# A change to a kernel

A Trainium2 kernel in raw Bass for eight cores. Each change is traced through the code before it is run; then its result is given, and at the end why.

## The inputs

The reference program's inputs, by name, type and shape, before any split over the cores:

~~~text
x: float32 [2, 2048, 512]
ctx_1024: float32 [2, 77, 512]
mask_BxS2_if1: int32 [2, 77]
L0_attn_W_q: float32 [512, 512]
L0_attn_W_k: float32 [512, 512]
L0_attn_W_v: float32 [512, 512]
L0_xattn_Wq: float32 [512, 512]
L0_xattn_Wk: float32 [512, 512]
L0_xattn_Wv: float32 [512, 512]
L0_xattn_Wo: float32 [512, 512]
L0_ffn_w1: float32 [2048, 512]
L0_ffn_b1: float32 [2048]
L0_ffn_w2: float32 [512, 2048]
L0_ffn_b2: float32 [512]
L1_attn_W_q: float32 [512, 512]
L1_attn_W_k: float32 [512, 512]
L1_attn_W_v: float32 [512, 512]
L1_attn_W_o: float32 [512, 512]
L1_attn_beta_param: float32 [16]
L1_xattn_w_sim: float32 [1536]
L1_xattn_b_sim: float32 [1]
L1_xattn_W_qv: float32 [2048, 512]
L1_xattn_b_qv: float32 [512]
L1_ffn_ln_scale: float32 [512]
L1_ffn_ln_bias: float32 [512]
L1_ffn_attn_w: float32 [512, 512]
L1_ffn_attn_b: float32 [512]
L1_ffn_gate_w: float32 [8, 512]
L1_ffn_w1: float32 [8, 512, 2048]
L1_ffn_b1: float32 [8, 2048]
L1_ffn_w2: float32 [8, 2048, 512]
L1_ffn_b2: float32 [8, 512]
L1_ffn_next_w: float32 [512, 512]
L1_ffn_next_b: float32 [512]
~~~

## The kernel

This version passes the check below. Parts that the changes do not touch are left out, as marked.

~~~python
from contextlib import ExitStack
import concourse.bass as bass
from concourse import mybir
F32 = mybir.dt.float32
BF16 = mybir.dt.bfloat16
I32 = mybir.dt.int32
ALU = mybir.AluOpType
ACT = mybir.ActivationFunctionType
AX_X = mybir.AxisListType.X
P = 128
B = 2
CORES = 8
PARTS = CORES // B
S = 2048
D = 512
DC = D // P
TB = S // P
OWN = TB // PARTS
LN_EPS = 1e-5
K = 77
H = 16
DK = D // H
HC = P // DK
NEG = -1e30
CONTEXT_AT = 5
F = 4 * D
# ... lines 27 to 30 left out
def run_stages(eng, stages, n=TB):
    for i in range(n + max(lag for lag, _ in stages)):
        for lag, stage in stages:
            if 0 <= i - lag < n:
                stage(i - lag, (i - lag) % 2)
def reached(eng, sem, t, k=1, per=1):
    eng.wait_ge(sem, t * per + k)
def freed(eng, sem, t, k=1, per=1, back=2, n=TB):
    t = min(t - back, n - 1)
    if t >= 0:
        eng.wait_ge(sem, t * per + k)
# ... lines 42 to 47 left out
class Phase:
# ... lines 49 to 52 left out
    def sb(self, name, shape, dt=F32):
        return self.ctx.enter_context(self.nc.sbuf_tensor(f"{self.name}_{name}", shape, dt))
    def banks(self, n=8):
        return self.ctx.enter_context(self.nc.psum_tensor(f"{self.name}_banks", [P, n, 512], F32))
# ... lines 57 to 63 left out
def l0_attention(nc, d, x, own, store, q_hat, gf, x0, ffn, ffn_raw, ffn_in, ident, ones, minus_half, consts):
    with ExitStack() as ctx:
        ph = Phase(nc, ctx, "a0")
# ... lines 67 to 92 left out
        ps = ph.banks()
        psT, psG = ps[:, 0], ps[:, 7]
# ... lines 95 to 116 left out
        block = ctx.enter_context(nc.Block())
# ... lines 118 to 141 left out
        def _(pool):
            nc.gpsimd.memset(acc, 0.0).then_inc(acc_zero, 1)
            nc.gpsimd.memset(x0.keys[:], 0.0).then_inc(keys_zero, 1)
# ... lines 145 to 173 left out
        def _(dve):
            def normalise(t, p):
# ... lines 176 to 217 left out
        def _(act):
            for j in range(3):
                act.dma_start(w[:, j], d["w_a0"][:, j]).then_inc(w_in[j], 16)
            def high_weights(t, p):
                for j in ((0,), (1, 2))[t] if t < 2 else ():
                    act.wait_ge(w_in[j], 16)
                    nc.scalar.copy(wh[:, j], w[:, j]).then_inc(wh_ready, 1)
            def high_x(t, p):
                reached(act, xnT_psum, t)
                freed(act, proj, t, 3, 3)
                nc.scalar.copy(xh[:, p].rearrange("p c t -> p (c t)"), psT).then_inc(xh_ready, 1)
            def square_sums(t, p):
# ... lines 230 to 238 left out
                nc.scalar.copy(v_sb[:, p, :], psV(p)).then_inc(act_qkv, 1)
            def context(t, p):
                if t == CONTEXT_AT:
                    act.wait_ge(k_psum, 1)
                    act.wait_ge(keys_zero, 1)
                    for g in range(HC):
                        r = slice(g * DK, (g + 1) * DK)
                        nc.scalar.activation(x0.keys[r, :, g * K:(g + 1) * K],
                                             psG[r, 0:DC * K].rearrange("p (j k) -> p j k", j=DC),
                                             ACT.Copy, scale=float(DK) ** -0.5).then_inc(k_kept, 1)
                if t == CONTEXT_AT + 1:
                    act.wait_ge(v_psum, 1)
                    nc.scalar.copy(x0.values[:].rearrange("k h n -> k (h n)"), psG[0:K]).then_inc(v_kept, 1)
                for n, (raw, arrived) in enumerate(((wq_raw, x0_in[0]), (wo_raw, x0_in[3]))):
                    if t == CONTEXT_AT + 2 + n:
                        act.wait_ge(arrived, 16)
                        nc.scalar.copy(x0.wh[:, n], raw).then_inc(wqo_high, 1)
            run_stages(act, [(1, high_x), (0, high_weights), (2, square_sums), (2, context)])
        @block.tensor
        def _(pe):
# ... lines 259 to 277 left out
            def context(t, p):
# ... lines 279 to 286 left out
                if t == CONTEXT_AT + 1:
                    pe.wait_ge(x0_in[2], 16)
                    pe.wait_ge(k_kept, HC)
# ... lines 290 to 299 left out
        self.keys = ph.sb("keys", [P, DC, HC * K])
        self.values = ph.sb("values", [K, H, DK])
# ... lines 302 to 313 left out
def l0_cross_attention(nc, d, x, q_hat, gf, x0, ffn, ident, identb, ones, minus_half, eps, consts):
    with ExitStack() as ctx:
        ph = Phase(nc, ctx, "x0")
# ... lines 317 to 321 left out
        qT = ph.sb("qT", [P, 2, DC, P])
# ... lines 323 to 329 left out
        inv = ph.sb("inv", [P, 2, H])
        pT = ph.sb("pT", [K, 2, HC, P])
        ah = ph.sb("ah", [P, 2, DC, P], BF16)
        al = ph.sb("al", [P, 2, DC, P], BF16)
        sums = ph.sb("sums", [P, 2, 4])
# ... lines 335 to 342 left out
        ps = ph.banks()
        psT, psQ, psV, psY = ps[:, 0], ps[:, 1], ps[:, 6], ps[:, 7]
        psS = lambda j: ps[:, 2 + j % 2, 0:HC * K].rearrange("t (n k) -> t n k", n=HC)
        psW = psY[:, 0:2]
        psP = lambda g: ps[0:K, 4 + g % 2]
# ... lines 348 to 359 left out
        block = ctx.enter_context(nc.Block())
# ... lines 361 to 388 left out
        def _(dve):
            def statistics(t, p):
# ... lines 391 to 399 left out
            def normalise(t, p):
# ... lines 401 to 404 left out
            def low_xn(t, p):
# ... lines 406 to 409 left out
            def tops(chunks):
                def stage(t, p):
                    for j in chunks:
                        reached(dve, scores, t, j + 1, DC)
                        freed(dve, exp_ready, t, j + 1, DC)
                        nc.vector.tensor_reduce(ntop[:, p, j * HC:(j + 1) * HC], psS(j), AX_X, ALU.max,
                                                negate=True).then_inc(top_ready, 1)
                return stage
            def divide(half):
                def stage(t, p):
                    heads = slice(half * H // 2, (half + 1) * H // 2)
                    reached(dve, exp_ready, t, 2 * half + 2, DC)
                    nc.vector.reciprocal(inv[:, p, heads], total[:, p, heads]).then_inc(inv_ready, 1)
# ... lines 423 to 427 left out
            def low_a(t, p):
# ... lines 429 to 432 left out
            def residual(t, p):
                reached(dve, y_psum, t)
                nc.vector.tensor_tensor(x[:, t], psY, x[:, t], ALU.add).then_inc(x_added, 1)
            def weight_means(t, p):
                if t == MEAN_AT - 1:
                    dve.wait_ge(summed, FFN_CHUNKS)
                    nc.vector.tensor_reduce(sum1[:], sums[:], AX_X, ALU.add).then_inc(sum_ready, 1)
                if t == MEAN_AT:
                    dve.wait_ge(sum_psum, 1)
                    nc.vector.tensor_scalar(mean[:], psW, 1.0 / (D * F), 1e-5, ALU.mult, ALU.max).then_inc(mean_ready, 1)
# ... lines 443 to 494 left out
        def _(act):
            def keep_qT(t, p):
                reached(act, qT_psum, t)
                freed(act, scores, t, DC, DC)
                nc.scalar.copy(qT[:, p].rearrange(flat), psQ).then_inc(qT_ready, 1)
            def exponentials(chunks):
# ... lines 501 to 511 left out
            def high_xn(t, p):
                reached(act, xnT_psum, t)
                freed(act, qT_psum, t)
                nc.scalar.copy(xh[:, p].rearrange(flat), psT).then_inc(xh_ready, 1)
            def keep_pT(chunks):
                def stage(t, p):
                    for g in chunks:
# ... lines 519 to 523 left out
                        nc.scalar.copy(pT[:, g % 2].rearrange("k n t -> k (n t)"), psP(g)).then_inc(pT_ready, 1)
                return stage
            def high_a(t, p):
                reached(act, attnT_psum, t)
                freed(act, y_psum, t)
                nc.scalar.copy(ah[:, p].rearrange(flat), psV).then_inc(ah_ready, 1)
            def weight_sums(t, p):
                for u in range(2 * t, min(2 * t + 2, FFN_CHUNKS)):
# ... lines 532 to 534 left out
                    nc.scalar.activation(ffn.ternary(0), ffn.raw(u), ACT.Abs,
                                         accum_out=sums[:, u // 4, u % 4:u % 4 + 1]).then_inc(summed, 1)
# ... lines 537 to 542 left out
        def _(pe):
            def turn_xn(t, p):
# ... lines 545 to 558 left out
            def queries(t, p):
# ... lines 560 to 608 left out
            def weight_sum(t, p):
                if t == MEAN_AT:
                    pe.wait_ge(sum_ready, 1)
                    pe.wait_ge(x_added, MEAN_AT - 4)
# ... lines 613 to 618 left out
        self.first = ph.sb("first", [P, 2, F], BF16)
# ... lines 620 to 633 left out
def l0_ffn(nc, d, x, ffn, inf, attn_in, ident, identb, ones, minus_half, eps, consts):
    with ExitStack() as ctx:
        ph = Phase(nc, ctx, "f0")
# ... lines 637 to 639 left out
        ps = ph.banks()
# ... lines 641 to 656 left out
        psT = ps[:, 0, 0:D // 2].bitcast(BF16)
        psH = lambda n: ps[:, 1 + n]
        psU = [ps[:, 5 + n].bitcast(BF16) for n in range(2)]
# ... lines 660 to 667 left out
        block = ctx.enter_context(nc.Block())
# ... lines 669 to 671 left out
        def _(sp):
# ... lines 673 to 676 left out
            sp.dma_start(inf.beta[:], d["beta"]).then_inc(inf.loaded, 16)
            sp.dma_start(inf.mine[:], d["mine"]).then_inc(inf.loaded, 16)
        @block.gpsimd
        def _(pool):
            nc.gpsimd.memset(inv_f[:], 1.0 / F).then_inc(made, 1)
# ... lines 682 to 712 left out
            def clear(t, p):
                if t == 0:
# ... lines 715 to 717 left out
                    for s in range(2):
                        pool.wait_ge(causal_made, 1 + s)
                        half = inf.causal[s * SEG:(s + 1) * SEG]
                        nc.gpsimd.affine_select(out=half, in_=half, compare_op=ALU.is_ge, fill=NEG, base=0,
                                                pattern=[[-1, SEG]], channel_multiplier=1).then_inc(causal_made, 1)
# ... lines 723 to 730 left out
        def _(dve):
            def statistics(t, p):
# ... lines 733 to 738 left out
            def normalise(t, p):
# ... lines 740 to 794 left out
            def residual(t, p):
                reached(dve, y_psum, t)
                reached(dve, b2_added, t)
                nc.vector.scalar_tensor_tensor(out=x[:, t], in0=psY, scalar=sh[:, p:p + 1], in1=x[:, t],
                                               op0=ALU.mult, op1=ALU.add).then_inc(x_added, 1)
            run_stages(dve, [(1, late(normalise)), (1, late(top_x)), (3, bound_h), (3, inverse_h), (3, scale_h), (2, bias),
                             (0, late(statistics)), (1, late(bound_x)), (0, late(mean_and_variance)), (1, late(quantise)),
                             (2, top_h),
                             (4, residual)])
        @block.scalar
        def _(act):
            def keep_qxT(t, p):
                reached(act, qxT_psum, t)
                freed(act, h_psum, t, 4, 4)
                nc.scalar.copy(qxT[:, p].rearrange("p c t -> p (c t)"), psT).then_inc(qxT_ready, 1)
            def keep_qhT(t, p):
                freed(act, y_psum, t)
                for n in range(2):
                    reached(act, qhT_psum, t, n + 1, 2)
                    nc.scalar.copy(qhT[:, p, 8 * n:8 * n + 8].rearrange("p c t -> p (c t)"), psU[n]).then_inc(qhT_ready, 1)
# ... lines 815 to 830 left out
            run_stages(act, [(3, scale_h), (2, gelu), (1, late(integers_of_x)), (2, square), (1, keep_qxT), (3, keep_qhT)])
        @block.tensor
        def _(pe):
            def turn_x(t, p):
# ... lines 835 to 837 left out
                freed(pe, qxT_ready, t, back=1)
                for c in range(DC):
                    mm = nc.tensor.transpose(psT[:, c * P:(c + 1) * P], tile[:, c * P:(c + 1) * P], identb[:])
                mm.then_inc(qxT_psum, 1)
            def turn_h(t, p):
                reached(pe, qh_ready, t)
                for n in range(2):
                    freed(pe, qhT_ready, t, n + 1, 2, back=1)
                    for c in range(8):
                        mm = nc.tensor.transpose(psU[n][:, c * P:(c + 1) * P],
                                                 qh[:, p, (8 * n + c) * P:(8 * n + c + 1) * P], identb[:])
                    mm.then_inc(qhT_psum, 1)
            def up(t, p):
                reached(pe, qxT_ready, t)
                for n in range(4):
                    freed(pe, h_biased, t, n + 1, 4, back=1)
# ... lines 854 to 857 left out
            def down(t, p):
                freed(pe, x_added, t, back=1)
# ... lines 860 to 864 left out
            run_stages(pe, [(2, up), (4, down), (1, turn_x), (3, turn_h)])
SEG = 64
class Infini:
    def __init__(self, ph, store, raw, raw_in):
        self.raw, self.raw_in = raw, raw_in
        self.wh = ph.sb("wh", [P, 4, DC, D], BF16)
        self.wl = ph.sb("wl", [P, 4, DC, D], BF16)
        self.beta = ph.sb("beta", [P, H])
# ... lines 873 to 882 stand in the diff
        self.store = store
    def room(self, u):
        return self.store[:, u * F:(u + 1) * F]
class Late:
    def __init__(self, ph, inf, ffn):
        self.ctxT = ph.sb("ctxT", [P, DC, K])
# ... lines 889 to 901 left out
        self.w2h, self.w2l = (ffn.first[:, n].rearrange("p (c n) -> p c n", c=DC) for n in range(2))
# ... lines 903 to 909 left out
def l1_attention(nc, d, x, own, inf, late, ident, identb, ones, minus_half, eps, consts):
    with ExitStack() as ctx:
        ph = Phase(nc, ctx, "a1")
        wh, wl, kdiag, vpair, memory, vd = inf.wh, inf.wl, inf.kdiag, inf.vpair, inf.memory, inf.vd
        beta, rest, causal, mine = inf.beta, inf.rest, inf.causal, inf.mine
        WQ, WK, WV, WO = range(4)
        score = inf.room(0).rearrange("p (b n k) -> p b n k", b=2, n=H)
        expo, relu = (inf.room(1)[:, n * 2 * D:(n + 1) * 2 * D].rearrange("p (w c s t) -> p w c s t", w=2, c=DC, s=2)
                      for n in range(2))
        pT = inf.room(2)[:, 0:2 * D].rearrange("p (g n t) -> p g n t", g=2, n=4)
        sk = inf.room(2)[:, 2 * D:4 * D].rearrange("p (b n) -> p b n", b=2)
# ... lines 921 to 929 left out
        mask = ph.sb("mask", [P, SEG], BF16)
        qT = ph.sb("qT", [P, 2, DC, P])
        skq = ph.sb("skq", [P, 2, DC, 4, SEG])
        v = ph.sb("v", [P, 2, D])
        den = ph.sb("den", [P, 2, H])
        rden = ph.sb("rden", [P, 2, H])
        rden_b = ph.sb("rden_b", [P, 2, H])
        v_prev = ph.sb("v_prev", [P, D])
        picked = ph.sb("picked", [P, D])
        from_memory = ph.sb("from_memory", [P, 2, D])
        top = ph.sb("top", [P, 2, H])
        total = ph.sb("total", [P, 2, H])
        inv = ph.sb("inv", [P, 2, H])
# ... lines 943 to 952 stand in the diff
                 "top_ready shifted e_ready pair_ready total_ready inv_ready invr_ready pT_psum pT_ready pv mixed_ready "
                 "a_ready aT_psum ah_ready al_ready y_psum x_added beta_made picked_ready chosen").split()
        (stats_done, mv_ready, rs_ready, one_made, mask_made, xn_ready, xnT_psum, xh_ready, xl_ready, q_psum, q_expo, q_relu,
         q_read, k_psum, k_expo, k_relu, k_read, v_psum, v_ready, sq_ready, sk_ready, skT_psum, sk_kept, readout,
         den_ready, rden_ready, beta_ready, vprev_ready, vd_ready, fm_ready, u_psum, m_ready, scores,
         top_ready, shifted, e_ready, pair_ready, total_ready, inv_ready, invr_ready, pT_psum, pT_ready, pv, mixed_ready,
         a_ready, aT_psum, ah_ready, al_ready, y_psum, x_added, beta_made, picked_ready,
         chosen) = (ph.sem(n) for n in names)
        block = ctx.enter_context(nc.Block())
# ... lines 962 to 971 stand in the diff
            return lambda t, p: stage() if t == TB - 1 else None
        def each(stage):
            return lambda t, p: stage(t) if t < DC else None
        @block.sync
        def _(sp):
            sp.dma_start(late.ctxT[:], d["ctxT"]).then_inc(late.small_in, 16)
# ... lines 978 to 985 left out
        @block.gpsimd
        def _(pool):
# ... lines 988 to 994 left out
            def layernorm_scale(t, p):
# ... lines 996 to 1001 left out
                for n, (to, a, b, op) in enumerate(steps):
# ... lines 1003 to 1005 left out
            def choose(t, p):
# ... lines 1007 to 1010 left out
                reached(pool, x_added, t)
# ... lines 1012 to 1022 left out
            run_stages(pool, [(0, layernorm_scale), (4, once(low_context)), (6, each(low_w2)),
                              (6, choose)])
        @block.vector
        def _(dve):
# ... lines 1027 to 1038 left out
            def statistics(t, p):
# ... lines 1040 to 1044 left out
            def low_xn(t, p):
# ... lines 1046 to 1048 left out
                nc.vector.tensor_tensor(xl[:, p].rearrange(flat), psT, xh[:, p].rearrange(flat),
                                        ALU.subtract).then_inc(xl_ready, 1)
            def low_a(t, p):
# ... lines 1052 to 1054 left out
                nc.vector.tensor_tensor(al[:, p].rearrange(flat), psT, ah[:, p].rearrange(flat),
                                        ALU.subtract).then_inc(al_ready, 1)
            def sigma_q(t, p):
                reached(dve, q_relu, t)
                freed(dve, readout, t, 2, 2)
                for s in range(2):
                    nc.vector.scalar_tensor_tensor(out=skq[:, p, :, 3 * s], in0=expo[:, 0, :, s], scalar=1.0,
                                                   in1=relu[:, 0, :, s], op0=ALU.min, op1=ALU.add).then_inc(sq_ready, 1)
            def sigma_k(t, p):
                reached(dve, k_relu, t)
                freed(dve, skT_psum, t)
                nc.vector.scalar_tensor_tensor(out=skq[:, p, :, 1:3], in0=expo[:, 1], scalar=1.0, in1=relu[:, 1],
                                               op0=ALU.min, op1=ALU.add).then_inc(sk_ready, 1)
            def read_memory(s):
# ... lines 1069 to 1080 stand in the diff
                    reached(dve, vprev_ready, t, s + 1, 2)
# ... lines 1082 to 1106 stand in the diff
                nc.vector.tensor_tensor(score[:, p], masked, top[:, p].unsqueeze(2).to_broadcast([P, H, SEG]),
                                        ALU.subtract).then_inc(shifted, 1)
            def sums(t, p):
                reached(dve, e_ready, t)
                nc.vector.tensor_reduce(total[:, p], score[:, p], AX_X, ALU.add).then_inc(total_ready, 1)
# ... lines 1112 to 1118 stand in the diff
                freed(dve, aT_psum, t)
                nc.vector.tensor_tensor(heads(a[:, p]), heads(psP), inv_r[:, p].unsqueeze(2).to_broadcast([P, H, DK]),
                                        ALU.mult).then_inc(mixed_ready, 1)
                reached(dve, mixed_ready, t)
                reached(dve, fm_ready, t, 2, 2)
                nc.vector.tensor_tensor(a[:, p], a[:, p], from_memory[:, p], ALU.add).then_inc(a_ready, 1)
            def choose_last():
                k = OWN - 1
                dve.wait_ge(x_added, TB)
                dve.wait_ge(chosen, TB - 1)
                nc.vector.scalar_tensor_tensor(out=own[:, k], in0=x[:, TB - 1], scalar=mine[:, PARTS - 1:PARTS],
                                               in1=own[:, k], op0=ALU.mult, op1=ALU.add)
# ... lines 1131 to 1138 stand in the diff
        def _(act):
            flat = "p c t -> p (c t)"
            halves = "p (c s t) -> p c s t"
            def normalise(t, p):
                reached(act, rs_ready, t, 4, 4)
                freed(act, xnT_psum, t)
                nc.scalar.activation(xn[:, p, :], x[:, t], ACT.Identity, scale=rs[:, p, 1:2],
                                     bias=rs[:, p, 3:4]).then_inc(xn_ready, 1)
            def high_xn(t, p):
                reached(act, xnT_psum, t)
                freed(act, v_psum, t)
                nc.scalar.copy(xh[:, p].rearrange(flat), psT).then_inc(xh_ready, 1)
            def high_a(t, p):
                reached(act, aT_psum, t)
                freed(act, y_psum, t)
                nc.scalar.copy(ah[:, p].rearrange(flat), psT).then_inc(ah_ready, 1)
            def keep_sk(t, p):
                reached(act, skT_psum, t)
                freed(act, u_psum, t, 2, 2)
                nc.scalar.copy(sk[:, p], psT).then_inc(sk_kept, 1)
            def keep_pT(t, p):
                for g in range(2):
                    reached(act, pT_psum, t, g + 1, 2)
                    nc.scalar.copy(pT[:, g].rearrange(flat), psS[:, g * 512:(g + 1) * 512]).then_inc(pT_ready, 1)
            def keep_q(t, p):
                reached(act, q_psum, t)
                freed(act, sq_ready, t, 2, 2, back=1)
                view = psA.rearrange(halves, c=DC, s=2)
                nc.scalar.activation(expo[:, 0], view, ACT.Exp).then_inc(q_expo, 1)
                nc.scalar.activation(relu[:, 0], view, ACT.Relu).then_inc(q_relu, 1)
                freed(act, scores, t)
                nc.scalar.activation(qT[:, p].rearrange(flat), psA, ACT.Copy, scale=float(DK) ** -0.5).then_inc(q_read, 1)
            def keep_k(t, p):
                reached(act, k_psum, t)
                freed(act, sk_ready, t, back=1)
# ... lines 1174 to 1183 stand in the diff
                freed(act, vd_ready, t, 2, 2)
                for s in range(2):
                    for n in range(2):
                        nc.scalar.copy(vpair[n * SEG:(n + 1) * SEG, p, s, :, n * DK:(n + 1) * DK],
                                       psA[rows[s]].rearrange("t (j n k) -> t n j k", n=2, k=DK)[:, n]).then_inc(pair_ready, 1)
                nc.scalar.copy(v[:, p], psA).then_inc(v_ready, 1)
            def exponentials(t, p):
                reached(act, shifted, t)
                nc.scalar.activation(score[:, p], score[:, p], ACT.Exp).then_inc(e_ready, 1)
            def high_context():
                act.wait_ge(late.g_ready, DC)
                nc.scalar.copy(late.gh[:], late.g[:]).then_inc(late.gh_ready, 1)
            def high_inner(c):
                act.wait_ge(late.inner_in, 16)
                nc.scalar.activation(late.inner_h[:, c], late.raw_inner[:, c], ACT.Copy,
                                     scale=late.norm[:, 0, c:c + 1]).then_inc(late.inner_high, 1)
            def high_w2(c):
                act.wait_ge(late.w2_in, 16)
                nc.scalar.copy(late.w2h[:, c], late.raw_w[:, c]).then_inc(late.w2_high, 1)
            act.wait_ge(inf.loaded, 32)
# ... lines 1204 to 1211 stand in the diff
            def turn_a(t, p):
                reached(pe, a_ready, t)
                freed(pe, sk_kept, t, back=-2)
                freed(pe, al_ready, t, back=1)
                for c in range(DC):
                    mm = nc.tensor.transpose(psT[:, c * P:(c + 1) * P], a[:, p, c * P:(c + 1) * P], ident[:])
                mm.then_inc(aT_psum, 1)
            def turn_xn(t, p):
                reached(pe, xn_ready, t)
                freed(pe, al_ready, t, back=4)
                freed(pe, sk_kept, t, back=2)
                freed(pe, xl_ready, t, back=1)
                for c in range(DC):
                    mm = nc.tensor.transpose(psT[:, c * P:(c + 1) * P], xn[:, p, c * P:(c + 1) * P], ident[:])
                mm.then_inc(xnT_psum, 1)
            def turn_sk(t, p):
                reached(pe, sk_ready, t)
                freed(pe, xl_ready, t, back=-1)
                freed(pe, al_ready, t, back=3)
                freed(pe, sk_kept, t, back=1)
                for c in range(DC):
                    mm = nc.tensor.transpose(psT[:, c * P:(c + 1) * P], skq[:, p, c, 1:3], ident[:])
                mm.then_inc(skT_psum, 1)
            def read_memory(s):
# ... lines 1236 to 1247 stand in the diff
                def stage(t, p):
                    r = rows[s]
                    reached(pe, sk_kept, t)
                    reached(pe, vd_ready, t, s + 1, 2)
# ... lines 1252 to 1258 stand in the diff
            def out_projection(t, p):
                reached(pe, al_ready, t)
                freed(pe, k_read, t, 4, 4, back=-3)
                passes = [(ah, wh), (al, wh), (ah, wl)]
                for n, (s, w) in enumerate(passes):
                    for c in range(DC):
                        mm = nc.tensor.matmul(psB, s[:, p, c, :], w[:, WO, c, :], start=n + c == 0,
                                              stop=n == 2 and c == DC - 1)
                mm.then_inc(y_psum, 1)
            def turned_projection(bank, weight, t, p):
                for j in range(DC):
                    for n, (w, s) in enumerate([(wh, xh), (wh, xl), (wl, xh)]):
# ... lines 1271 to 1274 left out
            def queries(t, p):
                reached(pe, xl_ready, t)
                freed(pe, v_ready, t, back=1)
                turned_projection(psA, WQ, t, p).then_inc(q_psum, 1)
            def keys(t, p):
                freed(pe, x_added, t, back=4)
                freed(pe, k_read, t, 4, 4, back=1)
                turned_projection(psB, WK, t, p).then_inc(k_psum, 1)
            def values(t, p):
                reached(pe, q_read, t)
                for n, (s, w) in enumerate([(xh, wh), (xl, wh), (xh, wl)]):
                    for c in range(DC):
                        mm = nc.tensor.matmul(psA, s[:, p, c, :], w[:, WV, c, :], start=n + c == 0,
                                              stop=n == 2 and c == DC - 1)
                mm.then_inc(v_psum, 1)
            def local_scores(t, p):
                reached(pe, k_read, t, 4, 4)
                freed(pe, pT_ready, t, 2, 2, back=1)
                if t == 0:
                    pe.wait_ge(mask_made, 1)
                for b in range(2):
# ... lines 1296 to 1304 stand in the diff
                pairs = score[:, p].rearrange("t (j n) k -> t j (n k)", n=2)
                for g in range(2):
                    for n in range(4):
                        mm = nc.tensor.transpose(psS[:, (4 * g + n) * P:(4 * g + n + 1) * P], pairs[:, 4 * g + n], ident[:])
                    mm.then_inc(pT_psum, 1)
            def attend(t, p):
                reached(pe, pair_ready, t, 4, 4)
# ... lines 1312 to 1324 stand in the diff
        eng.wait_ge(sem, value)
E = 8
LE = E // PARTS
UNITS = LE * FC
TE = TB // E
TN = TE * P
RING = 4
FIRST = 2
def l1_context_and_ffn(nc, d, x, own, out, stored, inf, late, ident, ones, minus_half, eps, consts):
# ... lines 1334 to 1337 left out
    with ExitStack() as ctx:
        ph = Phase(nc, ctx, "l1")
        raw = inf.store[:, 0:2 * F].rearrange("p (r n) -> p r n", r=RING)
# ... lines 1341 to 1356 left out
        weights = ph.sb("weights", [P, TB, DK])
# ... lines 1358 to 1362 left out
        inv = ph.sb("inv", [P, OWN])
        probs = ph.sb("probs", [P, 2, K])
        pT = ph.sb("pT", [K, OWN, P])
# ... lines 1366 to 1375 left out
        wc, sums = x[:, 12:14], x[:, 14]
# ... lines 1377 to 1381 left out
        ps = ph.banks()
        psT, psS, psH, psP, psM = (lambda p: ps[:, p]), ps[:, 2, 0:K], ps[:, 3], ps[0:K, 7, 0:P], ps[:, 3]
        psC = ps[:, 3, 0:DC]
        psW, psR, psB = ps[0:K, 4], ps[:, 5, 0:K], ps[:, 5, P:P + DC]
        psY, psX = (lambda k: ps[:, 4 + k]), (lambda p: ps[:, 2 + p])
        psU, psE, psN = (lambda u: ps[:, u % 2, 0:TN]), (lambda j: ps[:, 4 + j, 0:TN]), (lambda n: ps[:, 2 + n % 2])
# ... lines 1388 to 1396 left out
        (inv_ready, probs_ready, pT_psum, pT_ready, hq_psum, xf_ready, z_ready, zh_ready, zl_ready, z_used, b_added,
# ... lines 1398 to 1404 left out
        (wh_ready, wl_ready, h_psum, gelu_done, hh_ready, hl_ready, used, eh_ready, el_ready, n_psum, biased,
         last_ready, x_added) = (ph.sem(n) for n in (
# ... lines 1407 to 1426 left out
        def own_freed(eng, sem, k, n=1, per=1, back=2):
            freed(eng, sem, k, n, per, back, OWN)
# ... lines 1429 to 1431 left out
        block = ctx.enter_context(nc.Block())
        @block.sync
        def _(sp):
# ... lines 1435 to 1448 left out
            for t in range(OWN):
                sp.wait_ge(x_added, t + 1)
# ... lines 1451 to 1453 left out
        def _(pool):
# ... lines 1455 to 1508 left out
            for t in range(OWN):
                pool.wait_ge(last_ready, t + 1)
                tt(own[:, t], own[:, t], last[:, t % 2], ALU.add).then_inc(x_added, 1)
        @block.vector
        def _(dve):
            def statistics(t, p):
# ... lines 1515 to 1520 left out
            def low_xn(t, p):
# ... lines 1522 to 1525 left out
            def tops(t, p):
                reached(dve, sim_psum, t)
                nc.vector.tensor_reduce(ntop[:, t:t + 1], psS, AX_X, ALU.max, negate=True).then_inc(top_ready, 1)
            def common_row():
                dve.wait_ge(late.crow_psum, 1)
                nc.vector.tensor_scalar(late.crow[:], psR, late.bsim[:], None, ALU.add).then_inc(late.crow_ready, 1)
            def inner_bias():
                dve.wait_ge(late.bias_psum, DC)
                nc.vector.tensor_tensor(late.inner_bias[:], psB, late.attn_bias[:], ALU.add).then_inc(late.bias_ready, 1)
# ... lines 1535 to 1559 left out
            def divide(k, p):
                reached(dve, exp_ready, k)
                nc.vector.reciprocal(inv[:, k:k + 1], total[:, k:k + 1]).then_inc(inv_ready, 1)
                reached(dve, inv_ready, k)
                own_freed(dve, pT_psum, k)
                nc.vector.tensor_scalar(probs[:, p], expo[:, k], inv[:, k:k + 1], None, ALU.mult).then_inc(probs_ready, 1)
# ... lines 1566 to 1597 left out
            def low_a(k, p):
# ... lines 1599 to 1638 left out
        def _(act):
            def high_next(c):
                if c == 0:
                    act.wait_ge(next_in, 16)
                nc.scalar.copy(next_h[:, c], next_raw[:, c]).then_inc(next_high, 1)
            def high_weights(g):
# ... lines 1645 to 1647 left out
                nc.scalar.copy(wh[:, r].rearrange("p w c t -> p (w c t)"), raw[:, r]).then_inc(wh_ready, 1)
            def normalise(t, p):
# ... lines 1650 to 1652 left out
            def high_xn(t, p):
                reached(act, xnT_psum, t)
                freed(act, sim_psum, t, n=N)
                nc.scalar.copy(high(t, p).rearrange(flat), psT(p)).then_inc(xh_ready, 1)
            def exponentials(k, p):
# ... lines 1658 to 1664 left out
            def keep_context():
                act.wait_ge(late.cw_psum, 1)
                nc.scalar.copy(late.cw1, psW).then_inc(late.cw_kept, 1)
            def keep_sums():
                act.wait_ge(mean_psum, 1)
                nc.scalar.copy(sums, psM).then_inc(sums_ready, 1)
            def mean_weights():
                for c in range(DC):
                    act.wait_ge(wc_ready, c + 1)
                    nc.scalar.copy(wch[:, c], wc[:, c % 2]).then_inc(wch_ready, 1)
            def keep_pT(k, p):
                reached(act, pT_psum, k)
                nc.scalar.copy(pT[:, k], psP).then_inc(pT_ready, 1)
            def high_z(k, p):
                reached(act, z_ready, k)
                own_freed(act, z_used, k)
                nc.scalar.copy(zh[:, p].rearrange(flat), z[:, p]).then_inc(zh_ready, 1)
            def high_xs(k, p):
                reached(act, xsT_psum, k)
                own_freed(act, a_psum, k)
                nc.scalar.copy(xsh[:, p].rearrange(flat), psT(p)).then_inc(xsh_ready, 1)
            def high_a(k, p):
# ... lines 1687 to 1703 left out
            for g in range(UNITS):
# ... lines 1705 to 1711 left out
                nc.scalar.activation(hid[:, g % 2], psU(g), ACT.Gelu, bias=b1[:, e, f:f + 1]).then_inc(gelu_done, 1)
                act.wait_ge(gelu_done, g + 1)
                at_least(act, used, g - 1)
                nc.scalar.copy(hh[:, g % 2], hid[:, g % 2]).then_inc(hh_ready, 1)
# ... lines 1716 to 1723 left out
        def _(pe):
# ... lines 1725 to 1728 left out
            def turn_xn(t, p):
                reached(pe, xn_ready, t)
                freed(pe, xl_ready, t, n=N)
                turn(psT(p), normal(t)).then_inc(xnT_psum, 1)
# ... lines 1733 to 1775 left out
            def turn_probs(k, p):
                reached(pe, probs_ready, k)
                own_freed(pe, pT_ready, k, back=1)
                nc.tensor.transpose(psP, probs[:, p], ident[:]).then_inc(pT_psum, 1)
# ... lines 1780 to 1788 left out
            def project_context(k, p):
# ... lines 1790 to 1793 left out
                if k == OWN - 1:
                    pe.wait_ge(pT_ready, OWN)
# ... lines 1796 to 1807 left out
            def turn_xs(k, p):
                reached(pe, xs_ready, k)
                own_freed(pe, xsl_ready, k)
                turn(psT(p), xs[:, k]).then_inc(xsT_psum, 1)
# ... lines 1812 to 1867 left out
def build(nc, d, out):
    with ExitStack() as ctx:
        ph = Phase(nc, ctx, "all")
# ... lines 1871 to 1893 left out
        with ExitStack() as ctx2:
            ph = Phase(nc, ctx2, "store")
            store = ph.sb("store", [P, 2 * 4 * F])
# ... lines 1897 to 1913 left out
def layouts(i, core):
# ... lines 1915 to 1919 left out
    def rows(v):
# ... lines 1921 to 1964 left out
~~~

## The check

Each version is built for the chip and then run in the instruction-level simulator with its race detector on. The run must end, and the outputs must be finite and agree with the reference within bounds. A version can fail by a data race, a semaphore race, a deadlock, NaN or inf, wrong values, a read of memory that it has not written, or a refusal by the build. The simulator fills memory that was never written with NaN and refuses most reads of bytes that still belong to an earlier tile.

## Change 1, to the kernel above

~~~diff
--- before.py
+++ after.py
@@ -873,10 +873,10 @@
         self.rest = ph.sb("rest", [P, H])
         self.mine = ph.sb("mine", [P, PARTS])
         self.causal = ph.sb("causal", [P, SEG])
-        self.memory = ph.sb("memory", [P, DC, HC * (DK + 1)])
+        self.memory = ph.sb("memory", [P, DC, DK + 1])
         self.vd = ph.sb("vd", [P, 2, H, DK + 1])
-        self.kdiag_flat = store[:, 4 * F:6 * F]
-        self.kdiag = self.kdiag_flat.rearrange("p (b c s g t) -> p b c s g t", b=2, c=DC, s=2, g=HC)
+        self.kdiag_flat = store[:, 4 * F:5 * F]
+        self.kdiag = self.kdiag_flat.rearrange("p (b c s g t) -> p b c s g t", b=2, c=DC, s=2, g=2)
         self.vpair_flat = store[:, 3 * F:4 * F]
         self.vpair = self.vpair_flat.rearrange("p (b s j n) -> p b s j n", b=2, s=2, j=H // 2)
         self.loaded = ph.sem("loaded")
@@ -943,10 +943,10 @@
         inv_r = ph.sb("inv_r", [P, 2, H])
         a = ph.sb("a", [P, 2, D])
         ps = ph.banks()
-        psT, psA, psB, psP = ps[:, 0], ps[:, 1], ps[:, 2], ps[:, 5]
-        psS = ps[:, 3:5].rearrange("p b n -> p (b n)")
-        psM = (ps[:, 6:8].rearrange("p b (c n) -> p (b c) n", c=2)[:, :, 0:HC * (DK + 1)]
-               .rearrange("p c (g n) -> p c g n", g=HC))
+        psT, psA, psP, psB = ps[:, 0], ps[:, 1], ps[:, 6], ps[:, 7]
+        psS = ps[:, 2:4].rearrange("p b n -> p (b n)")
+        psR = [ps[:, first:first + HC, 0:DC * (DK + 1)].rearrange("p g (c n) -> p g c n", c=DC) for first in (4, 2)]
+        psU = ps[:, 4, 0:DC * (DK + 1)].rearrange("p (c n) -> p c n", c=DC)
         names = ("stats_done mv_ready rs_ready one_made mask_made xn_ready xnT_psum xh_ready xl_ready q_psum q_expo q_relu "
                  "q_read k_psum k_expo k_relu k_read v_psum v_ready sq_ready sk_ready skT_psum sk_kept readout "
                  "den_ready rden_ready beta_ready vprev_ready vd_ready fm_ready u_psum m_ready scores "
@@ -962,10 +962,10 @@
         rows = [slice(0, SEG), slice(SEG, P)]
         def heads(ap):
             return ap.rearrange("t (n k) -> t n k", k=DK)
-        def by_chunk(ap):
-            return ap.rearrange("t (c n k) -> t c n k", c=DC, k=DK)
+        def by_group(ap):
+            return ap.rearrange("t (c g k) -> t g c k", c=DC, k=DK)
         def for_each(ap):
-            return ap.rearrange("t (c n) -> t c n", c=DC).unsqueeze(3).to_broadcast([SEG, DC, HC, DK])
+            return ap.rearrange("t (g c) -> t g c", c=DC).unsqueeze(3).to_broadcast([SEG, HC, DC, DK])
         def once(stage):
             return lambda t, p: stage() if t == 0 else None
         def finish(stage):
@@ -1069,12 +1069,12 @@
                 def stage(t, p):
                     here, k_rows, q_rows = rows[s], rows[1 - s], rows[s]
                     reached(dve, readout, t, s + 1, 2)
-                    flat_den = den[:, s].rearrange("p (c n) -> p c n", c=DC)
-                    nc.vector.tensor_scalar(flat_den, psM[:, :, :, DK], 1e-6, None, ALU.add).then_inc(den_ready, 1)
+                    flat_den = den[:, s].rearrange("p (g c) -> p g c", c=DC)
+                    nc.vector.tensor_scalar(flat_den, psR[s][:, :, :, DK], 1e-6, None, ALU.add).then_inc(den_ready, 1)
                     reached(dve, den_ready, t, s + 1, 2)
                     nc.vector.reciprocal(rden[:, s], den[:, s]).then_inc(rden_ready, 1)
                     reached(dve, rden_ready, t, s + 1, 2)
-                    nc.vector.tensor_tensor(by_chunk(v_prev[here]), psM[k_rows, :, :, 0:DK], for_each(rden[k_rows, s]),
+                    nc.vector.tensor_tensor(by_group(v_prev[here]), psR[s][k_rows, :, :, 0:DK], for_each(rden[k_rows, s]),
                                             ALU.mult).then_inc(vprev_ready, 1)
                     if t == 0:
                         dve.wait_ge(beta_made, 2)
@@ -1082,25 +1082,25 @@
                     reached(dve, v_ready, t)
                     nc.vector.tensor_tensor(vd[here, p, :, 0:DK], heads(v[here, p]), heads(v_prev[here]),
                                             ALU.subtract).then_inc(vd_ready, 1)
-                    nc.vector.tensor_tensor(rden_b[q_rows, s], rden[q_rows, s], beta[q_rows], ALU.mult).then_inc(beta_ready, 1)
+                    nc.vector.tensor_tensor(rden_b[q_rows, s].rearrange("t (g c) -> t g c", c=DC),
+                                            rden[q_rows, s].rearrange("t (g c) -> t g c", c=DC),
+                                            beta[q_rows].rearrange("t (c g) -> t g c", c=DC), ALU.mult).then_inc(beta_ready, 1)
                     reached(dve, beta_ready, t, s + 1, 2)
                     freed(dve, a_ready, t)
-                    nc.vector.tensor_tensor(by_chunk(from_memory[here, p]), psM[q_rows, :, :, 0:DK],
+                    nc.vector.tensor_tensor(by_group(from_memory[here, p]), psR[s][q_rows, :, :, 0:DK],
                                             for_each(rden_b[q_rows, s]), ALU.mult).then_inc(fm_ready, 1)
                 return stage
             def remember(s):
                 def stage(t, p):
                     reached(dve, u_psum, t, s + 1, 2)
-                    for g in range(HC):
-                        r = slice(g * DK, (g + 1) * DK)
-                        block = memory[r].rearrange("p c (g n) -> p c g n", g=HC)[:, :, g]
-                        nc.vector.tensor_tensor(block, psM[r, :, g], block, ALU.add).then_inc(m_ready, 1)
+                    nc.vector.tensor_tensor(memory[:], psU, memory[:], ALU.add).then_inc(m_ready, 1)
                 return stage
-            def shift(t, p):
+            masked = psS.rearrange("t (n k) -> t n k", n=H)
+            def tops(t, p):
                 reached(dve, scores, t)
                 freed(dve, shifted, t)
-                masked = psS.rearrange("t (n k) -> t n k", n=H)
                 nc.vector.tensor_reduce(top[:, p], masked, AX_X, ALU.max).then_inc(top_ready, 1)
+            def shift(t, p):
                 reached(dve, top_ready, t)
                 freed(dve, total_ready, t)
                 freed(dve, pT_psum, t, 2, 2)
@@ -1112,7 +1112,10 @@
                 reached(dve, total_ready, t)
                 nc.vector.reciprocal(inv[:, p], total[:, p]).then_inc(inv_ready, 1)
                 reached(dve, inv_ready, t)
-                nc.vector.tensor_tensor(inv_r[:, p], inv[:, p], rest[:], ALU.mult).then_inc(invr_ready, 1)
+                by_chunk = "p (c r n) -> p c r n"
+                nc.vector.tensor_tensor(inv_r[:, p].rearrange(by_chunk, c=DC, n=2),
+                                        inv[:, p].rearrange("p (r c n) -> p c r n", c=DC, n=2),
+                                        rest[:].rearrange(by_chunk, c=DC, n=2), ALU.mult).then_inc(invr_ready, 1)
             def combine(t, p):
                 reached(dve, invr_ready, t)
                 reached(dve, pv, t)
@@ -1131,8 +1134,8 @@
             def residual(t, p):
                 reached(dve, y_psum, t)
                 nc.vector.tensor_tensor(x[:, t], psB, x[:, t], ALU.add).then_inc(x_added, 1)
-            run_stages(dve, [(4, shift), (3, read_memory(0)), (5, low_a), (4, sums), (3, remember(0)), (2, sigma_q),
-                             (1, low_xn), (0, statistics), (4, combine), (3, read_memory(1)), (2, sigma_k),
+            run_stages(dve, [(4, tops), (3, read_memory(0)), (4, shift), (5, low_a), (3, remember(0)), (2, sigma_q),
+                             (4, sums), (1, low_xn), (0, statistics), (2, sigma_k), (3, read_memory(1)), (4, combine),
                              (5, residual), (3, remember(1)), (1, once(context_weights)),
                              (10, each(low_inner)), (6, finish(choose_last))])
         @block.scalar
@@ -1174,10 +1177,11 @@
                 view = psB.rearrange(halves, c=DC, s=2)
                 nc.scalar.activation(expo[:, 1], view, ACT.Exp).then_inc(k_expo, 1)
                 nc.scalar.activation(relu[:, 1], view, ACT.Relu).then_inc(k_relu, 1)
+            def spread_k(t, p):
                 freed(act, scores, t)
                 for g in range(HC):
                     r = slice(g * DK, (g + 1) * DK)
-                    nc.scalar.copy(kdiag[r, p, :, :, g], psB[r].rearrange(halves, c=DC, s=2)).then_inc(k_read, 1)
+                    nc.scalar.copy(kdiag[r, p, :, :, g % 2], psB[r].rearrange(halves, c=DC, s=2)).then_inc(k_read, 1)
             def keep_v(t, p):
                 reached(act, v_psum, t)
                 freed(act, pv, t)
@@ -1204,8 +1208,8 @@
             nc.scalar.activation(beta[:], beta[:], ACT.Sigmoid).then_inc(beta_made, 1)
             act.wait_ge(beta_made, 1)
             nc.scalar.activation(rest[:], beta[:], ACT.Copy, scale=-1.0, bias=1.0).then_inc(beta_made, 1)
-            run_stages(act, [(3, keep_sk), (5, high_a), (4, exponentials), (2, keep_q), (4, keep_pT), (1, high_xn),
-                             (2, keep_k), (2, keep_v), (0, normalise), (3, once(high_context)), (5, each(high_w2)),
+            run_stages(act, [(3, keep_sk), (5, high_a), (2, keep_q), (4, exponentials), (2, keep_k), (1, high_xn),
+                             (4, keep_pT), (2, spread_k), (2, keep_v), (0, normalise), (3, once(high_context)), (5, each(high_w2)),
                              (9, each(high_inner))])
         @block.tensor
         def _(pe):
@@ -1236,12 +1240,18 @@
                 def stage(t, p):
                     reached(pe, sq_ready, t, 2, 2)
                     if s == 0:
-                        freed(pe, m_ready, t, 2 * HC, 2 * HC, back=1)
+                        freed(pe, m_ready, t, 2, 2, back=1)
+                        freed(pe, mixed_ready, t)
+                        freed(pe, x_added, t, back=3)
+                        reached(pe, k_read, t, HC, HC)
                     else:
-                        reached(pe, m_ready, t, HC, 2 * HC)
+                        reached(pe, m_ready, t, 1, 2)
+                        freed(pe, pT_ready, t, 2, 2, back=1)
                     for c in range(DC):
-                        mm = nc.tensor.matmul(psM[:, c].rearrange("p g n -> p (g n)"),
-                                              skq[:, p, c, 2 * s:2 * s + 2], memory[:, c], start=True, stop=True)
+                        for g in range(HC):
+                            r = slice(g * DK, (g + 1) * DK)
+                            mm = nc.tensor.matmul(psR[s][:, g, c], skq[r, p, c, 2 * s:2 * s + 2], memory[r, c],
+                                                  start=True, stop=True)
                     mm.then_inc(readout, 1)
                 return stage
             def sum_update(s):
@@ -1252,7 +1262,7 @@
                     reached(pe, fm_ready, t, s + 1, 2)
                     for h in range(H):
                         c, g = divmod(h, HC)
-                        mm = nc.tensor.matmul(psM[g * DK:(g + 1) * DK, c, g], sk[r, p, h * DK:(h + 1) * DK],
+                        mm = nc.tensor.matmul(psU[g * DK:(g + 1) * DK, c], sk[r, p, h * DK:(h + 1) * DK],
                                               vd[r, p, h], start=True, stop=True)
                     mm.then_inc(u_psum, 1)
                 return stage
@@ -1296,9 +1306,10 @@
                     nc.tensor.matmul(psS[:, b * 512:(b + 1) * 512], identb[:],
                                      mask[:].unsqueeze(1).to_broadcast([P, H // 2, SEG]), start=True, stop=False)
                 for c in range(DC):
-                    for s in range(2):
-                        mm = nc.tensor.matmul(psS[rows[s], c * HC * SEG:(c + 1) * HC * SEG], qT[:, p, c, rows[s]],
-                                              kdiag[:, p, c, s], start=False, stop=c % 2 == 1)
+                    for half, r in enumerate(rows):
+                        for s in range(2):
+                            mm = nc.tensor.matmul(psS[rows[s], (half * DC + c) * P:(half * DC + c + 1) * P],
+                                                  qT[r, p, c, rows[s]], kdiag[r, p, c, s], start=False, stop=c == DC - 1)
                 mm.then_inc(scores, 1)
             def turn_probs(t, p):
                 reached(pe, e_ready, t)
@@ -1312,13 +1323,14 @@
                 freed(pe, mixed_ready, t, back=1)
                 for g in range(2):
                     reached(pe, pT_ready, t, g + 1, 2)
-                    for j in range(4 * g, 4 * g + 4):
+                    for c in range(DC):
+                        j = 2 * c + g
                         for s in range(2):
-                            mm = nc.tensor.matmul(psP[rows[s], j * 2 * DK:(j + 1) * 2 * DK], pT[:, g, j % 4, rows[s]],
+                            mm = nc.tensor.matmul(psP[rows[s], j * 2 * DK:(j + 1) * 2 * DK], pT[:, g, c, rows[s]],
                                                   vpair[:, p, s, j], start=True, stop=True)
                 mm.then_inc(pv, 1)
-            run_stages(pe, [(3, turn_sk), (3, read_memory(0)), (5, turn_a), (2, queries), (4, turn_probs), (1, turn_xn),
-                            (3, sum_update(0)), (2, keys), (4, attend), (3, read_memory(1)), (2, values),
+            run_stages(pe, [(3, turn_sk), (3, read_memory(0)), (5, turn_a), (2, queries), (3, sum_update(0)), (2, keys),
+                            (1, turn_xn), (4, turn_probs), (2, values), (3, read_memory(1)), (4, attend),
                             (5, out_projection), (3, sum_update(1)), (3, local_scores)])
 def at_least(eng, sem, value):
     if value > 0:
~~~

### Trace

1. The hunks, in order:
 - `memory` becomes [128,4,33]; `kdiag_flat` becomes one F, with g=2.
 - Banks: `psT` 0, `psA` 1, `psS` 2-3, `psP` 6, `psB` 7; `psR[0]` 4-7, `psR[1]` 2-5; `psU` 4.
 - `by_group` and `for_each` use (g c) order.
 - DVE `read_memory` reads `psR[s]`; `rden_b` is permuted.
 - `remember` is one add, with one `m_ready` increment.
 - `shift` is split into `tops` and `shift`; `inv_r` is permuted.
 - Stage lists of DVE, ACT and PE are reordered; `spread_k` is split from `keep_k`.
 - PE `read_memory` gains waits and 32-row matmuls; `sum_update` writes `psU`; `local_scores` uses 64-row halves; `attend` uses `j = 2 * c + g`.

2. Shapes. `kdiag` is 2·4·2·2·64 = 2048 = F, which fits. `psR` takes 4·33 = 132 fp32 per bank, under 512. `psU` is [128,4,33], equal to `memory`. SBUF shrinks. The memsets that zero `kdiag_flat` and `memory` are in left-out lines.

3. Does the memory layout agree? Head h = 4c+g. `sum_update` writes `psU[g*DK:(g+1)*DK, c]` for all 16 heads, so every byte that `remember` reads is written. The readout contracts partitions 32g..32g+31 of `skq` with `memory[r, c]`, giving head 4c+g in `psR[s][:, g, c]`. For s=0, slots 0:2 hold q in rows 0-63 and k in rows 64-127; for s=1, k in 0-63 and q in 64-127. That matches `q_rows` and `k_rows`. Agreed.

4. Is (g c) order kept? `den` and `rden` are filled as (g c). `v_prev` and `from_memory` are written through "t (c g k) -> t g c k", the natural order, with `for_each` as (g c). `rden_b` takes `beta` through "(c g) -> g c". Both SBUF inputs start at the same partition, and each operation has at most one PSUM tensor. Three free dimensions fit the 3-D patterns. Closed.

5. Scores. `spread_k` writes group g into column block g%2, on partitions 32g. Half r contracts 64 partitions and writes columns (4·half+c)·128, so score position 8·half+2c+n holds head 4c+2·half+n. The last block ends at (4+3)·128+128 = 1024. `inv_r` reads `inv` as (r c n) and stores (c r n), the natural order. `turn_probs` puts pair 4g+c in `pT[:, g, c]`; `attend` pairs it with natural pair 2c+g. For c=3, g=1, j=7: heads 14 and 15. Correct.

6. Accumulation. The Trainium skill's PSUM page says a start clears the whole bank over the written quadrants, and that different row tiles must not write one bank together. The two mask matmuls start banks 2 and 3 and set every column. Half 0 then adds only in bank 2 and half 1 only in bank 3, all with `start=False`. In the readout, group g writes only bank first+g; each start there clears bits, but nothing accumulates. `sum_update(s)` has one 64-row tile, with column tiles in bank 4. No two row tiles meet in a bank within a burst.

7. PE order in pass i: turn_sk(i-3), RM0(i-3), turn_a(i-5), queries(i-2), SU0(i-3), keys(i-2), turn_xn(i-1), turn_probs(i-4), values(i-2), RM1(i-3), attend(i-4), out_projection(i-5), SU1(i-3), local_scores(i-3).

8. Bank 7: can RM0(t) overwrite `psB`? Its last users are keys(t) and out_projection(t-3). `reached(pe, k_read, t, HC, HC)` waits 4t+4, and `freed(pe, x_added, t, back=3)` waits t-2, which is residual(t-3). At t=0 they ask 4 and nothing; at t=8, 36 and 6; at t=15, 64 and 13. Can keys(i-2) overwrite `psR[0]` unread? SU0(i-3), issued earlier, waited `fm_ready` 2(i-3)+1, after DVE's last read of it. Out_projection(i-5) waits `k_read` for i-2, capped at 15. Each hand-over has a wait.

9. Bank 6: before RM0(t) came attend(t-2). `freed(pe, mixed_ready, t)` waits t-1, exactly combine(t-2). Attend(i-4) follows SU0's `fm_ready` wait. Nothing is left open here.

10. Banks 4-5: RM0 waits `m_ready` 2t; SU0 waits `fm_ready` 2t+1; RM1 waits `m_ready` 2t+1 through `reached(pe, m_ready, t, 1, 2)`; SU1 waits `fm_ready` 2t+2. At t=0 these are 0,1,1,2; at t=15, 30,31,31,32. DVE makes two `m_ready` increments per t. The `memory` adds are ordered through the same chain.

11. Banks 2-3: could RM1(i-3) overwrite transposed probabilities? `freed(pe, pT_ready, t, 2, 2, back=1)` waits both copies of i-4. Scores(i-4) were consumed earlier: turn_probs waits `e_ready`, which follows `shifted`. Local_scores(i-3) comes after SU1's wait on `fm_ready` 2t+2, so DVE has finished with `psR[1]`.

12. Does the reorder close a cycle? ACT pass: keep_sk(i-3), high_a(i-5), keep_q(i-2), exponentials(i-4), keep_k(i-2), high_xn(i-1), keep_pT(i-4), spread_k(i-2), keep_v(i-2), normalise(i). RM0's `k_read(i-3)`, `x_added(i-6)` and `mixed_ready(i-5)` all come from pass i-1. DVE shift(i-4) needs RM0's readout, already free. Keep_q needs queries, ahead of SU0. DVE remember0 needs SU0, which needs only earlier DVE work and `sk_kept`. Keep_k needs keys; high_xn needs turn_xn, whose `al_ready` for i-5 comes from low_a, early on DVE. Turn_probs needs exponentials, already passed. RM1 needs keep_pT and remember0. Keep_v waits `pv` of i-4, from attend, which needs keep_pT but not keep_v(i-2). Out_projection needs spread_k, ahead of keep_v. Residual and remember1 follow. No cycle, in the first pass (i=3, t=0) or the draining ones.

13. Buffers after the reorder. `spread_k` still waits `scores` of t-2 before rewriting `kdiag[p]`. Sigma_k(i-2) now precedes DVE RM1(i-3), but slot p was last read by the readouts of i-4, which DVE consumed in pass i-1. `tops` and `shift` keep `top_ready` between them. PT for t is rewritten after turn_probs(t), which follows attend(t-1) on PE, where the skill says matmuls complete in order.

14. Is a row tile at partition 96 with K=32 legal? The skill's TensorE page names 0/32/64/96 as start partitions for `lhsT` and `rhs`, so `skq[r]` and `memory[r, c]` satisfy it at g=3.

15. Forecast: no fault stands. The riskiest new access is RM0 writing bank 7 over `psB`; `reached(pe, k_read, t, HC, HC)` and `freed(pe, x_added, t, back=3)` close it. What remains is the unseen zeroing of the smaller `kdiag_flat`, and a builder limit on the 32-row operands.

Verdict before the run: it passes the check (chance of passing: 84 in 100).

### Result

The version passed the check. It also gave the right result on a Trainium2 chip.

## Why change 1 passed

A near version failed with a data race:

~~~text
PsumBankConflict: PSUM bank conflict (core 0): PE WRITE(a1_banks) and the earlier Activation READ(a1_banks) both use PSUM bank 7, partitions 0-31, and nothing orders them: the earlier instruction is Activation instruction #577 and engine PE is only synchronized with Activation instructions through #576.
Prior Instruction I-9264 : ACT TensorCopy out=[dt.float32@store_store_set+8192:[[16384, 32], [128, 8], [1, 64]]] in=[dt.float32@a1_banks_set+3584:[[4096, 32], [1, 512]]]  update:S[a1_k_read]++1
[cut]
~~~

From that version to this one:

~~~diff
--- before.py
+++ after.py
@@ -1244,6 +1244,8 @@
                         freed(pe, mixed_ready, t)
                         freed(pe, x_added, t, back=3)
+                        reached(pe, k_read, t, HC, HC)
                     else:
                         reached(pe, m_ready, t, 1, 2)
+                        freed(pe, pT_ready, t, 2, 2, back=1)
                     for c in range(DC):
                         for g in range(HC):
~~~

The easiest place to break is bank 7, which `psB` now shares with `psR[0]`: at g=3 `read_memory(0)` writes it. `spread_k(t)` reads `psB` late in the ACT pass. The line that keeps it right is `reached(pe, k_read, t, HC, HC)`, a wait for 4t+4.

The near version lacks that line. Its message names an ACT copy from `a1_banks_set+3584`, which is 7·512, on 32 partitions into the `kdiag` store. That is `spread_k` at g=0, against a PE write. The offset 8192 is p=0, so t is even, likely 0.

There the nearest ACT point PE knows is likely `high_xn` (#576), learned through `xl_ready` in `turn_sk`. The copy #577 comes after it. From t=3 on, `out_projection(t-3)` already waits for `k_read` 4t+4, so the new line carries t=0, 1 and 2.

The second added line, `freed(pe, pT_ready, t, 2, 2, back=1)`, holds `read_memory(1)` off banks 2-3 until both copies of the t-1 probabilities are taken. Without it nothing printed before that write waits for them. The near version lacks this line too, but its printed message is about bank 7; no run shown takes out this line alone.

The rule is in the message and in the Trainium skill's PSUM page: two engines may not use one bank and quadrant unordered.

The trace in hindsight. The forecast was right. Step 8 decided it, with 4, 36 and 64 for `k_read` and none, 6 and 13 for `x_added`; all recount correctly. Step 8 names the `k_read` wait of `out_projection` but does not draw what follows from it: for t of 3 or more `out_projection(t-3)` already waits for the same `k_read` count, so the new wait is the only cover for t=0 to 2. Step 11 rightly closes the other added wait, 2t on `pT_ready`. Steps 2 and 15 left the zeroing of `kdiag_flat` and `memory` to lines left out, and step 15 doubted the builder on 32-row operands; the simulator pass and the right result on the chip settle both for this kernel.

To carry over. When a matmul output moves into a PSUM bank that another stage reads late, check that PE's waits cover the last reader, by its own semaphore or by one that follows it, and test the first trips separately, where a later stage's wait does not yet stand in for it.
